# Reordering of the operand-split passes and load semaphores around the patch embedding, value and router matmuls, and a new engine for part of the second layer norm

A Trainium2 kernel in raw Bass, reviewed for correctness before it was run.

## The reference

~~~python
import numpy as np
import jax
import jax.numpy as jnp
def _softmax(x, axis=-1):
    return jax.nn.softmax(x, axis=axis)
def _gelu(x):
    return jax.nn.gelu(x, approximate=True)
def _silu(x):
    return jax.nn.silu(x)
def _sigmoid(x):
    return jax.nn.sigmoid(x)
def _layernorm(x, axis=-1, eps=1e-05):
    m = jnp.mean(x, axis=axis, keepdims=True)
    v = jnp.var(x, axis=axis, keepdims=True)
    return (x - m) / jnp.sqrt(v + eps)
def _scatter_add(tgt, idx, src, axis=0):
    return tgt.at[idx].add(src)
def _segment_sum(src, seg, n):
    return jax.ops.segment_sum(src, seg, n)
kernel_name = 'mk_vit_tower_d1_tok_img1024_r4_658b71'
def setup_inputs(seed: int=0):
    np.random.seed(seed)
    _w = jnp.asarray
    def _rec_inputs():
        import jax
        import jax.numpy as jnp
        _rk = jax.random.key(seed)
        x = 7.57192e-06 + 1.00007 * jax.random.normal(jax.random.fold_in(_rk, 1), (32, 3, 64, 64), jnp.float32)
        return x
    x = _rec_inputs()
    def _L0_tok_setup():
        import jax, jax.numpy as jnp
        import numpy as np
        IMG = 224
        PATCH = 16
        C_IN = 3
        D = 256
        B = 64
        PATCH_DIM = C_IN * PATCH * PATCH
        key = jax.random.key(seed)
        k1, k2, k3 = jax.random.split(key, 3)
        x = jax.random.normal(k1, (B, C_IN, IMG, IMG), dtype=jnp.float32)
        W = jax.random.normal(k2, (D, PATCH_DIM), dtype=jnp.float32) * (1.0 / np.sqrt(PATCH_DIM))
        b = jax.random.normal(k3, (D,), dtype=jnp.float32) * 0.02
        return {'x': x, 'W': W, 'b': b}
    _L0_tok_all = _L0_tok_setup()
    _L0_tok_in = {k: v for k, v in _L0_tok_all.items() if k in ('W', 'b')}
    del _L0_tok_all
    def _L0_attn_setup():
        import jax, jax.numpy as jnp
        import numpy as np
        EMB, HEADS, HIDDEN = (256, 16, 64)
        BS, N = (2, 512)
        key = jax.random.key(seed)
        ks = jax.random.split(key, 7)
        s_in = 1.0 / np.sqrt(EMB)
        s_u = 1.0 / np.sqrt(HEADS * HIDDEN)
        return {'x': jax.random.normal(ks[0], (BS, N, EMB), dtype=jnp.float32), 'w_q': jax.random.uniform(ks[1], (EMB, HEADS * HIDDEN), jnp.float32, -s_in, s_in), 'w_k': jax.random.uniform(ks[2], (EMB, HEADS * HIDDEN), jnp.float32, -s_in, s_in), 'w_v': jax.random.uniform(ks[3], (EMB, HEADS * HIDDEN), jnp.float32, -s_in, s_in), 'w_u': jax.random.uniform(ks[4], (HEADS * HIDDEN, EMB), jnp.float32, -s_u, s_u), 'b_u': jax.random.uniform(ks[5], (EMB,), jnp.float32, -s_u, s_u)}
    _L0_attn_all = _L0_attn_setup()
    _L0_attn_in = {k: v for k, v in _L0_attn_all.items() if k in ('w_q', 'w_k', 'w_v', 'w_u', 'b_u')}
    del _L0_attn_all
    def _L0_ffn_setup():
        import jax, jax.numpy as jnp
        import numpy as np
        H = 256
        E = 32
        I = 128
        TOP_K = 6
        IS = 256
        NORM_MIN = 1e-12
        B, S = (2, 256)
        key = jax.random.key(seed)
        ks = jax.random.split(key, 8)
        sc = 0.02
        return {'hidden_states': jax.random.normal(ks[0], (B, S, H), jnp.float32), 'router_weight': jax.random.normal(ks[1], (E, H), jnp.float32) * sc, 'e_score_bias': jnp.zeros((E,), jnp.float32), 'gate_up_proj': jax.random.normal(ks[2], (E, 2 * I, H), jnp.float32) * sc, 'down_proj': jax.random.normal(ks[3], (E, H, I), jnp.float32) * sc, 'shared_gate_w': jax.random.normal(ks[4], (IS, H), jnp.float32) * sc, 'shared_up_w': jax.random.normal(ks[5], (IS, H), jnp.float32) * sc, 'shared_down_w': jax.random.normal(ks[6], (H, IS), jnp.float32) * sc}
    _L0_ffn_all = _L0_ffn_setup()
    _L0_ffn_in = {k: v for k, v in _L0_ffn_all.items() if k in ('router_weight', 'e_score_bias', 'gate_up_proj', 'down_proj', 'shared_gate_w', 'shared_up_w', 'shared_down_w')}
    del _L0_ffn_all
    return {'x': x, 'L0_tok_W': _L0_tok_in['W'], 'L0_tok_b': _L0_tok_in['b'], 'L0_attn_w_q': _L0_attn_in['w_q'], 'L0_attn_w_k': _L0_attn_in['w_k'], 'L0_attn_w_v': _L0_attn_in['w_v'], 'L0_attn_w_u': _L0_attn_in['w_u'], 'L0_attn_b_u': _L0_attn_in['b_u'], 'L0_ffn_router_weight': _L0_ffn_in['router_weight'], 'L0_ffn_e_score_bias': _L0_ffn_in['e_score_bias'], 'L0_ffn_gate_up_proj': _L0_ffn_in['gate_up_proj'], 'L0_ffn_down_proj': _L0_ffn_in['down_proj'], 'L0_ffn_shared_gate_w': _L0_ffn_in['shared_gate_w'], 'L0_ffn_shared_up_w': _L0_ffn_in['shared_up_w'], 'L0_ffn_shared_down_w': _L0_ffn_in['shared_down_w']}
def reference(x, L0_tok_W, L0_tok_b, L0_attn_w_q, L0_attn_w_k, L0_attn_w_v, L0_attn_w_u, L0_attn_b_u, L0_ffn_router_weight, L0_ffn_e_score_bias, L0_ffn_gate_up_proj, L0_ffn_down_proj, L0_ffn_shared_gate_w, L0_ffn_shared_up_w, L0_ffn_shared_down_w):
    import jax
    import jax.numpy as jnp
    def _L0_tok_ref(x, W, b):
        import jax, jax.numpy as jnp
        import numpy as np
        IMG = 224
        PATCH = 16
        C_IN = 3
        D = 256
        B = 64
        PATCH_DIM = C_IN * PATCH * PATCH
        Bx, C, H, Wd = x.shape
        p = PATCH
        Hp, Wp = (H // p, Wd // p)
        patches = x.reshape(Bx, C, Hp, p, Wp, p).transpose(0, 2, 3, 1, 4, 5)
        patches = patches.reshape(Bx, -1, PATCH_DIM)
        return jnp.einsum('bnp,dp->bnd', patches, W) + b
    def _L0_attn_ref(x, w_q, w_k, w_v, w_u, b_u):
        import jax, jax.numpy as jnp
        import numpy as np
        EMB, HEADS, HIDDEN = (256, 16, 64)
        BS, N = (2, 512)
        bs, n, emb = x.shape
        h, hd = (HEADS, HIDDEN)
        q = (x @ w_q).reshape(bs, n, h, hd)
        k = (x @ w_k).reshape(bs, n, h, hd)
        v = (x @ w_v).reshape(bs, n, h, hd)
        scale = 1.0 / jnp.sqrt(jnp.asarray(hd, dtype=x.dtype))
        q = q * scale
        k = k * scale
        dot = jnp.einsum('bqhd,bkhd->bhqk', q, k)
        causal = jnp.tril(jnp.ones((n, n), dtype=bool))
        dot = jnp.where(causal, dot, jnp.asarray(-jnp.inf, dtype=dot.dtype))
        att = jax.nn.softmax(dot, axis=-1)
        out = jnp.einsum('bhqk,bkhd->bqhd', att, v).reshape(bs, n, h * hd)
        return out @ w_u + b_u
    def _L0_ffn_ref(hidden_states, router_weight, e_score_bias, gate_up_proj, down_proj, shared_gate_w, shared_up_w, shared_down_w):
        import jax, jax.numpy as jnp
        import numpy as np
        H = 256
        E = 32
        I = 128
        TOP_K = 6
        IS = 256
        NORM_MIN = 1e-12
        B, S = (2, 256)
        b, s, h = hidden_states.shape
        x = hidden_states.reshape(-1, h)
        T = x.shape[0]
        shared_out = jax.nn.silu(x @ shared_gate_w.T) * (x @ shared_up_w.T) @ shared_down_w.T
        xf = x.astype(jnp.float32)
        router_logits = xf @ router_weight.T
        routing_weights = jax.nn.softmax(router_logits, axis=-1)
        corrected = routing_weights + e_score_bias
        _, top_idx = jax.lax.top_k(corrected, TOP_K)
        top_w = jnp.take_along_axis(routing_weights, top_idx, axis=-1)
        top_w = top_w / jnp.clip(top_w.sum(axis=-1, keepdims=True), NORM_MIN)
        top_w = top_w.astype(x.dtype)
        combine = jnp.zeros((T, E), x.dtype).at[jnp.arange(T)[:, None], top_idx].add(top_w)
        gu = jnp.einsum('th,eih->tei', x, gate_up_proj)
        gate, up = jnp.split(gu, 2, axis=-1)
        hmid = jax.nn.silu(gate) * up
        y = jnp.einsum('tei,ehi->teh', hmid, down_proj)
        out = jnp.einsum('teh,te->th', y, combine) + shared_out
        return out.reshape(b, s, h)
    h = _L0_tok_ref(x, L0_tok_W, L0_tok_b)
    h = h + _L0_attn_ref(_layernorm(h, axis=-1), L0_attn_w_q, L0_attn_w_k, L0_attn_w_v, L0_attn_w_u, L0_attn_b_u)
    h = h + _L0_ffn_ref(_layernorm(h, axis=-1), L0_ffn_router_weight, L0_ffn_e_score_bias, L0_ffn_gate_up_proj, L0_ffn_down_proj, L0_ffn_shared_gate_w, L0_ffn_shared_up_w, L0_ffn_shared_down_w)
    return h
_drawn_inputs = setup_inputs
def setup_inputs(seed=0):
    import zlib
    import numpy as np
    out = dict(_drawn_inputs(seed))
    spreads = {'L0_ffn_e_score_bias': (0.0, 0.8)}
    factors = {'L0_attn_w_q': 8.0,
     'L0_attn_w_k': 8.0,
     'L0_attn_b_u': 3.118,
     'L0_ffn_router_weight': 8.0,
     'L0_ffn_gate_up_proj': 8.0,
     'L0_ffn_down_proj': 8.0,
     'L0_ffn_shared_gate_w': 3.419,
     'L0_ffn_shared_up_w': 3.426,
     'L0_ffn_shared_down_w': 3.409}
    for name, (base, spread) in spreads.items():
        noise = np.random.default_rng([zlib.crc32(name.encode()), seed]).standard_normal(out[name].shape)
        drawn = base * np.exp(spread * noise) if base else spread * noise
        out[name] = jnp.asarray(drawn.astype(out[name].dtype))
    for name, factor in factors.items():
        out[name] = (out[name] * factor).astype(out[name].dtype)
    return out
~~~

## The kernel before

This version passed the check below.

Parts that the change does not touch are left out, as marked.

~~~python
from contextlib import ExitStack
import concourse.bass as bass
from concourse import mybir
P = 128
F32 = mybir.dt.float32
F32R = mybir.dt.float32r
I32 = mybir.dt.int32
U32 = mybir.dt.uint32
ALU = mybir.AluOpType
ACT = mybir.ActivationFunctionType
AX_X = mybir.AxisListType.X
BANK = 512
BLOCK = 32
SEQ = 16
HEAD = 64
TOP_K = 6
LN_EPS = 1e-5
NORM_MIN = 1e-12
MASKED = -3.0e38
OUTDONE = 3.0e38
MASK_COPIES = 8
LIST = 52
CTL_N = LIST
C_IDENT = 0
C_MASK = C_IDENT + P
C_IOTA = C_MASK + MASK_COPIES * BLOCK
C_BEFORE = C_IOTA + 32
C_SLOT = C_BEFORE + 32
C_NUMBER = C_SLOT + LIST
C_ONE = C_NUMBER + 1
C_COLS = C_ONE + 1
def vit_block(nc, xp_d, w_tok_d, b_tok_d, wq_d, wk_d, wv_d, wu_d, bu_d, router_d, ebias_d, experts_d,
              consts_d, out_d):
    KP = xp_d.shape[0]
    T = xp_d.shape[2]
    NT = T // P
    D = w_tok_d.shape[2]
    KD = D // P
    DA = wq_d.shape[2]
    NG = DA // P
    NITEM = experts_d.shape[0]
    E = router_d.shape[2]
    SHARED = NITEM - E
    LAST = 2
    EARLY = 4
    SPREAD = 2
    GU = KD * 2 * P
    ITEM = GU + D
    RAW = 4
    PEEL = SHARED + EARLY
    SPAN = 16
    SCORE_SCALE = 1.0 / HEAD
    comb_d = nc.dram_tensor("combine_rows", [E, T], F32, kind="Internal").ap()
    with ExitStack() as ctx:
        def sb(name, shape, dt=F32):
            return ctx.enter_context(nc.sbuf_tensor(name, shape, dt))
        def sem(name):
            return ctx.enter_context(nc.semaphore(name))
        ps = [ctx.enter_context(nc.psum_tensor(f"bank{i}", [P, BANK], F32)) for i in range(2)]
        score_ps = [ctx.enter_context(nc.psum_tensor(f"score_ps{i}", [P, 2 * BANK], F32)) for i in range(2)]
        ps += [ctx.enter_context(nc.psum_tensor(f"bank{i}", [P, BANK], F32)) for i in range(6, 8)]
# ... lines 62 to 110 left out
        stats = sb("stats", [P, NT, 6])
        mv = sb("mv", [P, NT, 2])
        std = sb("std", [P, NT + 1])
        rstd = sb("rstd", [P, NT])
        q_t = sb("q_t", [P, 2, T])
        k_t = sb("k_t", [P, 2, T])
# ... lines 117 to 126 left out
        o_lo = sb("o_lo", [P, NG, T], F32R)
        xp_hi = o_hi[:, :, :].rearrange("p g n -> p (g n)")[:, 0:KP * T].rearrange("p (c n) -> p c n", c=KP)
        xp_lo = o_lo[:, :, :].rearrange("p g n -> p (g n)")[:, 0:KP * T].rearrange("p (c n) -> p c n", c=KP)
        wt_hi = wu_hi[:, 0:KP, :]
        wt_lo = wu_lo[:, 0:KP, :]
        xp3 = xp[:, :].rearrange("p (c n) -> p c n", c=KP)
        rl = sb("rl", [P, NT, E])
        re_ = sb("re", [P, NT, E])
# ... lines 135 to 141 left out
        r4 = sb("r4", [P, 6, NT])
        active = sb("active", [E, 1])
        pos = sb("pos", [E, 1])
        b8 = sb("b8", [1, 8])
        bi8 = sb("bi8", [1, 8], U32)
        bif = sb("bif", [1, 8])
        early_row = sb("early_row", [1, EARLY, E])
        early_col = sb("early_col", [E, EARLY])
        early_sel = sb("early_sel", [E, SPREAD, P])
        late = sb("late", [E, 1])
        place = sb("place", [E, LIST])
        ctl = sb("ctl", [1, CTL_N + 1], I32)
        o_sb = v_sb[:, 1, 0:KD * T].rearrange("p (k n) -> p k n", k=KD)
        logits_t = v_sb[0:E, 2, 0:T]
        comb_t = v_sb[0:E, 2, T:2 * T]
        tok_in = [sem(f"tok_in{c}") for c in range(KP)]
        const_in = sem("const_in")
        bias_in = sem("bias_in")
        ebias_in = sem("ebias_in")
        small_in = sem("small_in")
        warm_ok = sem("warm_ok")
        rt_zero = sem("rt_zero")
        one_ok = sem("one_ok")
        eps_ok = sem("eps_ok")
        b_hi_ok = sem("b_hi_ok")
        b_lo_ok = sem("b_lo_ok")
        tok_hi_ok = sem("tok_hi_ok")
        tok_lo_ok = sem("tok_lo_ok")
        early_ok = sem("early_ok")
        row_ok = sem("row_ok")
        col_mm = sem("col_mm")
# ... lines 173 to 183 left out
        var_ok = sem("var_ok")
        std_ok = sem("std_ok")
        xn_ready = sem("xn_ready")
        xt_ps = sem("xt_ps")
        xt_hi_ok = sem("xt_hi_ok")
        xt_lo_ok = sem("xt_lo_ok")
        w_hi_v = sem("w_hi_v")
        w_hi_ok = sem("w_hi_ok")
# ... lines 192 to 202 left out
        q_mm = sem("q_mm")
        k_mm = sem("k_mm")
        q_ok = sem("q_ok")
        k_ok = sem("k_ok")
        sc_mm = sem("sc_mm")
        sc_out = sem("sc_out")
        sc_sub = sem("sc_sub")
        pr_ok = sem("pr_ok")
        pt_zero = sem("pt_zero")
        pt_ok = sem("pt_ok")
        pv_mm = sem("pv_mm")
        o_hi_ok = sem("o_hi_ok")
        o_full_ok = sem("o_full_ok")
        o_lo_ok = sem("o_lo_ok")
        o_lo_last = sem("o_lo_last")
        inverse_ok = sem("inverse_ok")
        xn_first = sem("xn_first")
        xt_full_ok = sem("xt_full_ok")
        xt_lo_first = sem("xt_lo_first")
        hb_ok = sem("hb_ok")
        u_mm = sem("u_mm")
        step = sem("step")
        rt_mm = sem("rt_mm")
        rt_sub = sem("rt_sub")
        rt_exp = sem("rt_exp")
        chosen_ok = sem("chosen_ok")
        comb_ok = sem("comb_ok")
        ct_mm = sem("ct_mm")
        cnt_mm = sem("cnt_mm")
        ct_ok = sem("ct_ok")
        act_ok = sem("act_ok")
        pos_mm = sem("pos_mm")
# ... lines 235 to 252 left out
        def gate_bank(j):
            return banks[0 if j % 2 == 0 else 6]
        def up_bank(j):
            return banks[1 if j % 2 == 0 else 7]
        U_BANK = [6, 7, 0, 1]
        X1_BANK = [4, 5, 6, 7]
        X2_BANK = [2, 3, 6, 7]
        def v_bank(t, half):
            return 2 * half + t % 2
        block = ctx.enter_context(nc.Block())
        @block.sync
        def _(sp):
            sp.dma_start(b_tok[:, :], b_tok_d).then_inc(bias_in, 16)
            sp.dma_start(e_bias[:, :], ebias_d.broadcast_to([P, E])).then_inc(ebias_in, 16)
            for c in range(KP):
                sp.dma_start(xp[:, c * T:(c + 1) * T], xp_d[c]).then_inc(tok_in[c], 16)
                sp.dma_start(w_tok[:, c, :], w_tok_d[c]).then_inc(tok_in[c], 16)
            for i, w in enumerate((wv_d, wq_d, wk_d)):
                sp.dma_start(stage3[:, i], w.rearrange("k p n -> p k n")).then_inc(w_in[i], 16)
                if i == 0:
                    sp.dma_start(consts[:, :], consts_d).then_inc(const_in, 16)
            sp.dma_start(b_u[:, :], bu_d.broadcast_to([P, D])).then_inc(small_in, 16)
            sp.dma_start(rt_raw[:, :, :], router_d.rearrange("k p n -> p k n")).then_inc(small_in, 16)
            for half in range(2):
                sp.wait_ge(w_lo_v[half], 1)
            sp.dma_start(wu_raw, wu_d.rearrange("g p n -> p g n")).then_inc(wu_in, 16)
            sp.wait_ge(tok_lo_ok, 2 * KP)
            def load_weights(e, b):
                sp.dma_start(raw[:, b, :], experts_d[bass.ds(e, 1)].rearrange("e p n -> (e p) n")
                             ).then_inc(raw_in[b], 16)
            for j in range(SHARED):
                sp.dma_start(raw[:, j, :], experts_d[E + j]).then_inc(raw_in[j], 16)
# ... lines 285 to 317 left out
            sp.wait_ge(stored, 16 * KD)
        @block.tensor
        def _(pe):
            def keep_warm(count, bank):
                for _ in range(count):
                    pe.matmul(banks[bank], warm[:, 0:P], warm[:, :], start=True, stop=True)
            pe.wait_ge(warm_ok, 1)
            keep_warm(6, 7)
            pe.wait_ge(b_hi_ok, 1)
            pe.wait_ge(one_ok, 2)
            for t in range(NT):
                pe.matmul(banks[t][:, 0:D], one_r[:, :], b_hi[:, :], start=True, stop=False)
            pe.wait_ge(b_lo_ok, 1)
            for t in range(NT):
                pe.matmul(banks[t][:, 0:D], one_r[:, :], b_lo[:, :], start=False, stop=False)
            keep_warm(2, 7)
            for c in range(KP):
                pe.wait_ge(tok_hi_ok, 2 * c + 2)
                for p in range(3):
                    if p == 1:
                        pe.wait_ge(tok_lo_ok, 2 * c + 1)
                    if p == 2:
                        pe.wait_ge(tok_lo_ok, 2 * c + 2)
                    for t in range(NT):
                        mm = pe.matmul(banks[t][:, 0:D], (xp_hi, xp_hi, xp_lo)[p][:, c, t * P:(t + 1) * P],
                                       (wt_hi, wt_lo, wt_hi)[p][:, c, :], start=False,
                                       stop=(c == KP - 1 and p == 2))
                        if c == KP - 1 and p == 2:
                            mm.then_inc(tok_mm, 1)
            def transpose_tile(nth, t, bank):
                if nth == 1 and t < 2:
                    pe.wait_ge(xn_first, t + 1)
                else:
                    pe.wait_ge(xn_ready, nth * (NT - 2) + t + 1)
                for k in range(KD):
                    mm = pe.transpose(banks[bank][:, k * P:(k + 1) * P], xn[:, t, k * P:(k + 1) * P], ident)
                mm.then_inc(xt_ps, 1)
            def value_half(t, half):
                pe.wait_ge(xt_hi_ok, t + 1)
                pe.wait_ge(xt_lo_ok, t + 1)
                if t >= 2:
                    pe.wait_ge(v_ok_a if half == 0 else v_ok_v, t - 1)
                else:
                    pe.wait_ge(h_ready, v_bank(t, half) + 1)
                cols = slice(half * BANK, (half + 1) * BANK)
                for i in range(3 * KD):
                    k, p = i // 3, i % 3
                    xs = (xt_hi, xt_hi, xt_lo)[p][:, k, t * P:(t + 1) * P]
                    ws = (w_hi3, w_lo3, w_hi3)[p][:, 0, k, cols]
                    mm = pe.matmul(banks[v_bank(t, half)], xs, ws, start=(i == 0), stop=(i == 3 * KD - 1))
                mm.then_inc(v_mm_a if half == 0 else v_mm_v, 1)
            pe.wait_ge(row_ok, 1)
            for i in range(EARLY):
                mm = pe.matmul(banks[7][0:E, i:i + 1], early_row[:, i, :], one_row[:, 0:1], start=True, stop=True)
            mm.then_inc(col_mm, 1)
            pe.wait_ge(const_in, 16)
            keep_warm(6, 6)
            transpose_tile(0, 0, X1_BANK[0])
            keep_warm(2, 6)
            transpose_tile(0, 1, X1_BANK[1])
            keep_warm(1, 6)
            pe.wait_ge(w_hi_v, 1)
            pe.wait_ge(w_lo_v[0], 1)
# ... lines 381 to 392 left out
            def project(g, which, bank, done):
                cols = slice(g * P, (g + 1) * P)
                for i in range(3 * KD):
                    k, p = i // 3, i % 3
                    ws = (w_hi3, w_hi3, w_lo3)[p][:, which, k, cols]
                    xs = (xt_hi, xt_lo, xt_hi)[p][:, k, :]
                    mm = pe.matmul(banks[bank], ws, xs, start=(i == 0), stop=(i == 3 * KD - 1))
                mm.then_inc(done, 1)
            def scores(g):
                pe.wait_ge(q_ok, g + 1)
                pe.wait_ge(k_ok, g + 1)
                if g < 2:
                    pe.wait_ge(v_ok_a, NT)
                    pe.wait_ge(v_ok_v, NT)
                else:
                    pe.wait_ge(sc_out, g - 1)
                for t in range(NT):
                    for a in range(2):
                        rows = slice(HEAD * a, HEAD * (a + 1))
                        mm = pe.matmul(score_ps[g % 2][:, (a * NT + t) * P:(a * NT + t + 1) * P],
                                       q_t[rows, g % 2, t * P:(t + 1) * P],
                                       k_t[rows, g % 2, t * P:(t + 1) * P], start=True, stop=True)
                mm.then_inc(sc_mm, 1)
            def values(g):
                pe.wait_ge(pt_ok, g + 1)
                if g < 2:
                    pe.wait_ge(xt_lo_ok, NT)
                else:
                    pe.wait_ge(o_full_ok, g - 1)
                for a in range(2):
                    for t in range(NT):
                        mm = pe.matmul(banks[4 + g % 2][HEAD * a:HEAD * (a + 1), t * P:(t + 1) * P],
                                       v_sb[:, t, (2 * g + a) * HEAD:(2 * g + a + 1) * HEAD],
                                       p_t[:, g % 2, a * NT + t, :], start=True, stop=True)
                mm.then_inc(pv_mm, 1)
            def output(g, tiles=range(NT)):
                pe.wait_ge(o_hi_ok, g + 1)
# ... lines 430 to 435 left out
                for t in tiles:
# ... lines 437 to 441 left out
                    if g == NG - 1:
                        mm.then_inc(u_mm, 1)
            pe.wait_ge(w_hi_ok, 2)
            pe.wait_ge(w_lo_q, 1)
# ... lines 446 to 484 left out
            pe.wait_ge(sc_out, NG)
            keep_warm(3, 3)
            for t in range(NT):
                output(NG - 1, [t])
            keep_warm(1, 3)
            pe.wait_ge(o_lo_last, LAST)
            def add_residual(t):
                pe.wait_ge(h2_ok, t + 1)
                for k in range(KD):
                    pe.matmul(banks[4 + k][:, t * P:(t + 1) * P], h[:, t, k * P:(k + 1) * P], ident,
                              start=(t == 0), stop=False, skip_group_check=True)
            add_residual(0)
            add_residual(1)
            keep_warm(1, 3)
            add_residual(2)
            transpose_tile(1, 0, X2_BANK[0])
            add_residual(3)
            transpose_tile(1, 1, X2_BANK[1])
            keep_warm(2, 0)
            transpose_tile(1, 2, X2_BANK[2])
            keep_warm(2, 0)
            transpose_tile(1, 3, X2_BANK[3])
            keep_warm(3, 0)
            pe.wait_ge(rt_hi_ok, 1)
            pe.wait_ge(rt_lo_ok, 1)
            pe.wait_ge(xt_hi_ok, 2 * NT)
            pe.wait_ge(xt_lo_first, 2)
            pe.wait_ge(xt_lo_ok, 2 * NT - 2)
            for i in range(3 * KD):
                k, p = i // 3, i % 3
                mm = pe.matmul(banks[2], (rt_hi, rt_hi, rt_lo)[p][:, k, :], (xt_hi, xt_lo, xt_hi)[p][:, k, :],
                               start=(i == 0), stop=(i == 3 * KD - 1))
            mm.then_inc(rt_mm, 1)
            def half_item(j, b, half, bank, done):
                for i in range(3 * KD):
                    k, p = i // 3, i % 3
                    at = k * 2 * P + half * P
                    ws = (ex_hi, ex_hi, ex_lo)[p][:, b % 2, at:at + P]
                    xs = (xt_hi, xt_lo, xt_hi)[p][:, k, :]
                    mm = pe.matmul(bank, ws, xs, start=(i == 0), stop=(i == 3 * KD - 1))
                mm.then_inc(done, 1)
            def gate(j, b):
                pe.wait_ge(gu_hi_ok, j + 1)
                pe.wait_ge(gu_lo_ok, j + 1)
                if not (type(j) is int and j < 2):
                    pe.wait_ge(silu_ok, j - 1)
                half_item(j, b, 0, gate_bank(b), gate_mm)
            def up(j, b):
                if not (type(j) is int and j < 2):
                    pe.wait_ge(hm_ok, j - 1)
                half_item(j, b, 1, up_bank(b), up_mm)
            def down(j, b):
# ... lines 537 to 539 left out
                for p in range(3):
                    if p == 2:
                        pe.wait_ge(hm_lo_ok, j + 1)
                    for m in range(KD):
                        ws = (ex_hi, ex_lo, ex_hi)[p][:, b % 2, GU + m * P:GU + (m + 1) * P]
                        hs = (hm_hi, hm_hi, hm_lo)[p][:, b % 2, :]
                        mm = pe.matmul(banks[4 + m], ws, hs, start=False, stop=(p == 2),
                                       skip_group_check=True)
                mm.then_inc(down_mm, 1)
            gate(0, 0)
            pe.wait_ge(lt_ok, 1)
            for t in range(NT):
                mm = pe.transpose(banks[3][:, t * E:(t + 1) * E], logits_t[:, t * P:(t + 1) * P],
                                  consts[0:E, C_IDENT:C_IDENT + E])
            mm.then_inc(lt_mm, 1)
            up(0, 0)
            gate(1, 1)
            up(1, 1)
            pe.wait_ge(chosen_ok, 1)
            for t in range(NT):
                mm = pe.matmul(banks[2][0:E, 0:1], chosen[:, t, :], one_col, start=(t == 0), stop=(t == NT - 1))
            mm.then_inc(cnt_mm, 1)
            gate(2, 2)
            pe.wait_ge(act_ok, 1)
# ... lines 564 to 571 left out
            for t in range(NT):
                mm = pe.transpose(banks[3][0:E, t * P:(t + 1) * P], comb[:, t, :], ident)
            mm.then_inc(ct_mm, 1)
            gate(3, 3)
            down(1, 1)
# ... lines 577 to 595 left out
                                with pe.If(n > first + i + (b - PEEL)):
                                    gate(j, r)
                                    up(j, r)
                                with pe.If(n > first + i + (b - PEEL - 1)):
                                    down(j - 1, (r - 1) % RAW)
                            pe.nop()
        @block.scalar
        def _(act):
            def split_hi(dst, src, done):
                nc.scalar.activation(dst, src, ACT.Copy).then_inc(done, 1)
            act.wait_ge(bias_in, 16)
            split_hi(b_hi[:, :], b_tok[:, :], b_hi_ok)
            act.wait_ge(one_ok, 1)
            split_hi(one_r[:, :], one_row[:, :], one_ok)
            for c in range(KP):
                act.wait_ge(tok_in[c], 32)
                split_hi(wt_hi[:, c, :], w_tok[:, c, :], tok_hi_ok)
                split_hi(xp_hi[:, c, :], xp3[:, c, :], tok_hi_ok)
            def root_table():
                nc.scalar.activation(std[:, NT:NT + 1], eps_col, ACT.Sqrt)
            act.wait_ge(eps_ok, 1)
            root_table()
            def root(nth, t):
                act.wait_ge(var_ok, nth * NT + t + 1)
                nc.scalar.activation(std[:, t:t + 1], mv[:, t, 1:2], ACT.Sqrt, bias=eps_col).then_inc(std_ok, 1)
            def xt_high(nth, t, bank):
                act.wait_ge(xt_ps, nth * NT + t + 1)
                src = banks[bank][:, 0:D].rearrange("p (k n) -> p k n", k=KD)
                if nth == 1 and t < 2:
                    nc.scalar.activation(xt_full[:, t], src, ACT.Copy).then_inc(xt_full_ok, 1)
                split_hi(xt_hi[:, :, t * P:(t + 1) * P], src, xt_hi_ok)
            def h_copy(t):
                act.wait_ge(xn_ready, t + 1)
                nc.scalar.activation(h[:, t, :], banks[t][:, 0:D], ACT.Copy).then_inc(h_ready, 1)
            def wv_high(half):
                act.wait_ge(w_in[0], 16)
                cols = slice(half * BANK, (half + 1) * BANK)
                split_hi(w_hi3[:, 0, :, cols], stage3[:, 0, :, cols], w_hi_v)
            wv_high(0)
            wv_high(1)
# ... lines 636 to 650 left out
            act.wait_ge(w_in[1], 16)
            split_hi(w_hi3[:, 1], stage3[:, 1], w_hi_ok)
            act.wait_ge(w_in[2], 16)
            split_hi(w_hi3[:, 2], stage3[:, 2], w_hi_ok)
            xt_high(0, 3, X1_BANK[3])
            for t in range(1, NT):
# ... lines 657 to 766 left out
        def _(pool):
            pool.memset(p_t[:, :, :, :], 0.0).then_inc(pt_zero, 1)
            def split_lo(dst, src, hi, done):
                pool.tensor_tensor(dst, src, hi.bitcast(F32), ALU.subtract).then_inc(done, 1)
            for w in (rt_hi, rt_lo):
                ins = pool.memset(w[:, :, :].bitcast(F32), 0.0)
            ins.then_inc(rt_zero, 1)
            pool.wait_ge(w_hi_v, 2)
            second = slice(BANK, 2 * BANK)
            split_lo(w_lo3[:, 0, :, second], stage3[:, 0, :, second], w_hi3[:, 0, :, second], w_lo_v[1])
            pool.wait_ge(w_hi_ok, 1)
            split_lo(w_lo3[:, 1], stage3[:, 1], w_hi3[:, 1], w_lo_q)
            pool.wait_ge(rt_hi_ok, 1)
            split_lo(rt_lo[:, :, 0:E], rt_raw[:, :, :], rt_hi[:, :, 0:E], rt_lo_ok)
            pool.wait_ge(small_in, 32)
            for t in range(NT):
                pool.wait_ge(h_ready, t + 1)
                pool.tensor_tensor(h[:, t, :], h[:, t, :], b_u[:, :], ALU.add).then_inc(hb_ok, 1)
            for g in range(NG):
                pool.wait_ge(wu_hi_ok, g + 1)
                split_lo(wu_lo[:, g, :], wu_raw[:, g, :], wu_hi[:, g, :], wu_lo_ok)
                if 1 <= g <= NG - LAST:
                    pool.wait_ge(o_hi_ok, g)
                    split_lo(o_lo[:, g - 1, :], o_full[:, (g - 1) % 2, :], o_hi[:, g - 1, :], o_lo_ok)
            for r in range(2):
                pool.wait_ge(inverse_ok, r + 1)
                pool.tensor_scalar(xn[:, r, :], h[:, r, :], mv[:, r, 0:1], rstd[:, r:r + 1],
                                   ALU.subtract, ALU.mult).then_inc(xn_first, 1)
            for r in range(2):
                pool.wait_ge(xt_hi_ok, NT + r + 1)
                pool.wait_ge(xt_full_ok, r + 1)
                cols = slice(r * P, (r + 1) * P)
                split_lo(xt_lo[:, :, cols], xt_full[:, r], xt_hi[:, :, cols], xt_lo_first)
            def gate_up_low(j, b):
                pool.wait_ge(gu_hi_ok, j + 1)
                split_lo(ex_lo[:, b % 2, 0:GU], raw[:, b, 0:GU], ex_hi[:, b % 2, 0:GU], gu_lo_ok)
            def down_low(j, b):
                pool.wait_ge(dn_hi_ok, j + 1)
                split_lo(ex_lo[:, b % 2, GU:ITEM], raw[:, b, GU:ITEM], ex_hi[:, b % 2, GU:ITEM], dn_lo_ok)
            gate_up_low(0, 0)
            for j in range(1, PEEL):
                if j < 3:
                    down_low(j - 1, (j - 1) % RAW)
                    gate_up_low(j, j % RAW)
                else:
                    gate_up_low(j, j % RAW)
                    down_low(j - 1, (j - 1) % RAW)
            down_low(PEEL - 1, (PEEL - 1) % RAW)
            pool.wait_ge(ctl_ok, 1)
            n = pool.value_load(ctl[0:1, CTL_N:CTL_N + 1], min_val=TOP_K - EARLY, max_val=E)
            with pool.Fori(PEEL, PEEL + E, SPAN) as first:
                with pool.If(n > first + (-PEEL)):
                    with pool.Fori(0, SPAN, RAW) as i:
                        with pool.If(n > first + i + (-PEEL)):
                            for b in range(RAW):
                                with pool.If(n > first + i + (b - PEEL)):
                                    gate_up_low(first + i + b, (PEEL + b) % RAW)
                                    down_low(first + i + b, (PEEL + b) % RAW)
                            pool.nop()
        @block.vector
        def _(dve):
# ... lines 828 to 834 left out
            def settle():
                dve.wait_ge(step, steps[0])
            def tt(out, a, b, op):
                return dve.tensor_tensor(out, a, b, op)
            dve.memset(warm[:, :], 0.0).then_inc(warm_ok, 1)
            dve.memset(one_row[:, :], 1.0).then_inc(one_ok, 1)
            dve.memset(eps_col, LN_EPS).then_inc(eps_ok, 1)
            done(dve.memset(corr[:, :, E:], OUTDONE))
            dve.wait_ge(ebias_in, 16)
            done(dve.max(b8[:, :], e_bias[0:1, :]))
            settle()
            dve.max_index(bi8[:, :], b8[:, :], e_bias[0:1, :]).then_inc(early_ok, 1)
            dve.wait_ge(early_ok, 1)
            done(dve.tensor_copy(bif[:, :], bi8[:, :]))
            dve.wait_ge(b_hi_ok, 1)
            tt(b_lo[:, :], b_tok[:, :], b_hi[:, :].bitcast(F32), ALU.subtract).then_inc(b_lo_ok, 1)
            for c in range(KP):
                dve.wait_ge(tok_hi_ok, 2 * c + 1)
                tt(wt_lo[:, c, :], w_tok[:, c, :], wt_hi[:, c, :].bitcast(F32), ALU.subtract).then_inc(tok_lo_ok, 1)
                dve.wait_ge(tok_hi_ok, 2 * c + 2)
                tt(xp_lo[:, c, :], xp3[:, c, :], xp_hi[:, c, :].bitcast(F32), ALU.subtract).then_inc(tok_lo_ok, 1)
            dve.wait_ge(const_in, 16)
            settle()
            for i in range(EARLY):
                ins = dve.tensor_scalar(early_row[:, i, :], iota, bif[:, i:i + 1], None, ALU.is_equal)
            ins.then_inc(row_ok, 1)
            dve.wait_ge(w_hi_v, 1)
            first = slice(0, BANK)
            tt(w_lo3[:, 0, :, first], stage3[:, 0, :, first], w_hi3[:, 0, :, first].bitcast(F32),
               ALU.subtract).then_inc(w_lo_v[0], 1)
            def summary(nth, t):
                need(stat[nth, t])
                dve.bn_aggr(mv[:, t, :], stats[:, t, :]).then_inc(var_ok, 1)
            def invert(nth, t):
                dve.wait_ge(std_ok, nth * NT + t + 1)
                inverse[nth, t] = done(dve.reciprocal(rstd[:, t:t + 1], std[:, t:t + 1]))
            def normalise(nth, t, src):
                need(inverse[nth, t])
                dve.tensor_scalar(xn[:, t, :], src, mv[:, t, 0:1], rstd[:, t:t + 1],
                                  ALU.subtract, ALU.mult).then_inc(xn_ready, 1)
            stat, inverse = {}, {}
            def xt_low(nth, t, bank):
                dve.wait_ge(xt_hi_ok, nth * NT + t + 1)
                cols = slice(t * P, (t + 1) * P)
                src = banks[bank][:, 0:D].rearrange("p (k n) -> p k n", k=KD)
                tt(xt_lo[:, :, cols], src, xt_hi[:, :, cols].bitcast(F32), ALU.subtract).then_inc(xt_lo_ok, 1)
            def first_norm(t, part):
                src = banks[t][:, 0:D]
                if part == 0:
                    dve.wait_ge(tok_mm, t + 1)
                    stat[0, t] = done(dve.bn_stats(stats[:, t, :], src))
                elif part == 1:
                    summary(0, t)
                elif part == 2:
                    invert(0, t)
                elif part == 3:
                    normalise(0, t, src)
                else:
                    xt_low(0, t, X1_BANK[t])
            for t, part in ((0, 0), (0, 1), (1, 0), (0, 2), (1, 1), (0, 3), (2, 0), (1, 2), (2, 1), (1, 3),
                            (0, 4), (3, 0), (2, 2), (2, 3), (3, 1), (1, 4), (3, 2), (3, 3)):
                first_norm(t, part)
            dve.wait_ge(col_mm, 1)
            done(dve.tensor_copy(early_col[:, :], banks[7][0:E, 0:EARLY]))
# ... lines 899 to 911 left out
            dve.wait_ge(w_hi_ok, 2)
            tt(w_lo3[:, 2], stage3[:, 2], w_hi3[:, 2].bitcast(F32), ALU.subtract).then_inc(w_lo_k, 1)
            for t in range(2, NT):
                v_copy(t)
            def o_low(g):
                dve.wait_ge(o_hi_ok, g + 1)
                tt(o_lo[:, g, :], banks[4 + g % 2], o_hi[:, g, :].bitcast(F32), ALU.subtract).then_inc(o_lo_last, 1)
            dve.wait_ge(const_in, 16)
            dve.wait_ge(pt_zero, 1)
            for g in range(NG):
# ... lines 922 to 925 left out
                for r in range(P // BLOCK):
                    part = slice(r * BLOCK, (r + 1) * BLOCK)
                    ins = dve.scalar_tensor_tensor(out=sc[part], in0=src[part, :, part], scalar=SCORE_SCALE,
                                                   in1=mask8[part], op0=ALU.mult, op1=ALU.add)
                ins.then_inc(sc_out, 1)
                settle()
                dve.wait_ge(sc_out, g + 1)
                done(dve.tensor_reduce(mx[:, :], sc[:, :, :], AX_X, ALU.max))
                settle()
                tt(sc[:, :, :], sc[:, :, :], mx[:, :].unsqueeze(2).broadcast_to([P, A8, BLOCK]),
                   ALU.subtract).then_inc(sc_sub, 1)
                if g == NG - 1:
                    o_low(g - 1)
                dve.wait_ge(pr_ok, g + 1)
                done(dve.tensor_reduce(sm[:, :], pr[:, g % 2], AX_X, ALU.add))
                settle()
                done(dve.reciprocal(ri[:, :], sm[:, :]))
                settle()
                done(tt(pn[:, :, :], pr[:, g % 2], ri[:, :].unsqueeze(2).broadcast_to([P, A8, BLOCK]), ALU.mult))
                settle()
                if g >= 2:
                    dve.wait_ge(pv_mm, g - 1)
                for r in range(P // BLOCK):
                    part = slice(r * BLOCK, (r + 1) * BLOCK)
                    ins = dve.transpose(p_t[part, g % 2, :, part], pn[part])
                ins.then_inc(pt_ok, 1)
            o_low(NG - 1)
            def second_norm(t, part):
                src = h[:, t, :]
                if part == 0:
                    dve.wait_ge(u_mm, t + 1)
                    dve.wait_ge(hb_ok, t + 1)
                    tt(src, banks[U_BANK[t]][:, 0:D], src, ALU.add).then_inc(h2_ok, 1)
                elif part == 1:
                    dve.wait_ge(h2_ok, t + 1)
                    stat[1, t] = done(dve.bn_stats(stats[:, t, :], src))
                elif part == 2:
                    summary(1, t)
                elif part == 3 and t < 2:
                    dve.wait_ge(std_ok, NT + t + 1)
                    dve.reciprocal(rstd[:, t:t + 1], std[:, t:t + 1]).then_inc(inverse_ok, 1)
                elif part == 3:
                    invert(1, t)
                elif part == 4:
                    normalise(1, t, src)
                else:
                    xt_low(1, t, X2_BANK[t])
            for t, part in ((0, 0), (1, 0), (0, 1), (2, 0), (0, 2), (1, 1), (0, 3), (1, 2), (2, 1),
                            (1, 3), (3, 0), (2, 2), (3, 1), (2, 3), (3, 2), (2, 4), (3, 3), (3, 4),
                            (2, 5), (3, 5)):
                second_norm(t, part)
            def h_make(j, b, row=None):
                dve.wait_ge(silu_ok, j + 1)
                act_g = gate_act[:, b % 2, :]
                if row is not None:
                    tt(act_g, act_g, row, ALU.mult).then_inc(gc_ok, 1)
                    dve.wait_ge(gc_ok, j - SHARED + 1)
                dve.wait_ge(up_mm, j + 1)
                if not (type(j) is int and j < 2):
                    dve.wait_ge(hm_hi_ok, j - 1)
                    dve.wait_ge(hm_lo_ok, j - 1)
                tt(h_mid[:, b % 2, :], up_bank(b), act_g, ALU.mult).then_inc(hm_ok, 1)
            def h_low(j, b):
                if not (type(j) is int and j < 2):
                    dve.wait_ge(down_mm, j - 1)
                dve.wait_ge(hm_hi_ok, j + 1)
                tt(hm_lo[:, b % 2, :], h_mid[:, b % 2, :], hm_hi[:, b % 2, :].bitcast(F32),
                   ALU.subtract).then_inc(hm_lo_ok, 1)
            def over_experts(x):
                return x.unsqueeze(2).broadcast_to([P, NT, E])
# ... lines 996 to 998 left out
            settle()
            tt(rl[:, :, :], logits, over_experts(r4[:, 0, :]), ALU.subtract).then_inc(rt_sub, 1)
            dve.wait_ge(rt_exp, 1)
            done(dve.tensor_reduce(r4[:, 1, :], re_[:, :, :], AX_X, ALU.add))
            settle()
            done(dve.reciprocal(r4[:, 2, :], r4[:, 1, :]))
            settle()
            done(tt(rw[:, :, :], re_[:, :, :], over_experts(r4[:, 2, :]), ALU.mult))
            settle()
            done(tt(corr[:, :, 0:E], rw[:, :, :], e_bias[:, :].unsqueeze(1).broadcast_to([P, NT, E]), ALU.add))
            settle()
            for t in range(NT):
# ... lines 1011 to 1019 left out
            dve.wait_ge(cnt_mm, 1)
            dve.tensor_scalar(active[:, :], banks[2][0:E, 0:1], 1.0, late[:, :], ALU.min, ALU.mult).then_inc(act_ok, 1)
            settle()
            done(dve.tensor_reduce(r4[:, 3, :], picked[:, :, :], AX_X, ALU.add))
# ... lines 1024 to 1030 left out
            settle()
            tt(comb[:, :, :], picked[:, :, :], over_experts(r4[:, 5, :]), ALU.mult).then_inc(comb_ok, 1)
            dve.wait_ge(act_ok, 1)
            dve.tensor_scalar(place[:, :], slots, pos[:, :], active[:, :], ALU.is_equal,
                              ALU.mult).then_inc(place_ok, 1)
            h_make(1, 1)
            dve.wait_ge(list_mm, 1)
# ... lines 1038 to 1064 left out
def _constants():
# ... lines 1066 to 1071 left out
    c[:, C_MASK:C_MASK + MASK_COPIES * BLOCK] = np.tile(np.where(seen, 0.0, MASKED), (1, MASK_COPIES))
# ... lines 1073 to 1078 left out
def kernel(x, L0_tok_W, L0_tok_b, L0_attn_w_q, L0_attn_w_k, L0_attn_w_v, L0_attn_w_u, L0_attn_b_u,
# ... lines 1080 to 1118 left out
    args = [nc.dram_tensor(k, a.shape, F32, kind="ExternalInput").ap() for k, a in arrays.items()]
    out = nc.dram_tensor("out_t", (d // P, P, patches.shape[0]), F32, kind="ExternalOutput").ap()
# ... lines 1121 to 1125 left out
~~~

## The change

The change lets work start as soon as its own operands exist. Each patch chunk and each embedding-weight chunk gets its own DMA semaphore, so the scalar engine can round the patches before the weights land, and the three-pass products take their operands in that new order. The value and router products run both passes on the high part of the activations first and wait for the low part only before the last pass. The second layer norm of tiles 0 and 1 moves from GpSimd to the vector engine, which drops two semaphores and a cross-engine hop.

~~~diff
--- before.py
+++ after.py
@@ -153,9 +153,10 @@
         ctl = sb("ctl", [1, CTL_N + 1], I32)
         o_sb = v_sb[:, 1, 0:KD * T].rearrange("p (k n) -> p k n", k=KD)
         logits_t = v_sb[0:E, 2, 0:T]
         comb_t = v_sb[0:E, 2, T:2 * T]
-        tok_in = [sem(f"tok_in{c}") for c in range(KP)]
+        patches_in = [sem(f"patches_in{c}") for c in range(KP)]
+        w_tok_in = [sem(f"w_tok_in{c}") for c in range(KP)]
         const_in = sem("const_in")
         bias_in = sem("bias_in")
         ebias_in = sem("ebias_in")
         small_in = sem("small_in")
@@ -214,10 +215,8 @@
         o_hi_ok = sem("o_hi_ok")
         o_full_ok = sem("o_full_ok")
         o_lo_ok = sem("o_lo_ok")
         o_lo_last = sem("o_lo_last")
-        inverse_ok = sem("inverse_ok")
-        xn_first = sem("xn_first")
         xt_full_ok = sem("xt_full_ok")
         xt_lo_first = sem("xt_lo_first")
         hb_ok = sem("hb_ok")
         u_mm = sem("u_mm")
@@ -264,10 +263,10 @@
         def _(sp):
             sp.dma_start(b_tok[:, :], b_tok_d).then_inc(bias_in, 16)
             sp.dma_start(e_bias[:, :], ebias_d.broadcast_to([P, E])).then_inc(ebias_in, 16)
             for c in range(KP):
-                sp.dma_start(xp[:, c * T:(c + 1) * T], xp_d[c]).then_inc(tok_in[c], 16)
-                sp.dma_start(w_tok[:, c, :], w_tok_d[c]).then_inc(tok_in[c], 16)
+                sp.dma_start(xp[:, c * T:(c + 1) * T], xp_d[c]).then_inc(patches_in[c], 16)
+                sp.dma_start(w_tok[:, c, :], w_tok_d[c]).then_inc(w_tok_in[c], 16)
             for i, w in enumerate((wv_d, wq_d, wk_d)):
                 sp.dma_start(stage3[:, i], w.rearrange("k p n -> p k n")).then_inc(w_in[i], 16)
                 if i == 0:
                     sp.dma_start(consts[:, :], consts_d).then_inc(const_in, 16)
@@ -329,40 +328,38 @@
                 pe.matmul(banks[t][:, 0:D], one_r[:, :], b_hi[:, :], start=True, stop=False)
             pe.wait_ge(b_lo_ok, 1)
             for t in range(NT):
                 pe.matmul(banks[t][:, 0:D], one_r[:, :], b_lo[:, :], start=False, stop=False)
-            keep_warm(2, 7)
+            keep_warm(1, 7)
             for c in range(KP):
                 pe.wait_ge(tok_hi_ok, 2 * c + 2)
                 for p in range(3):
                     if p == 1:
                         pe.wait_ge(tok_lo_ok, 2 * c + 1)
                     if p == 2:
                         pe.wait_ge(tok_lo_ok, 2 * c + 2)
                     for t in range(NT):
-                        mm = pe.matmul(banks[t][:, 0:D], (xp_hi, xp_hi, xp_lo)[p][:, c, t * P:(t + 1) * P],
-                                       (wt_hi, wt_lo, wt_hi)[p][:, c, :], start=False,
+                        mm = pe.matmul(banks[t][:, 0:D], (xp_hi, xp_lo, xp_hi)[p][:, c, t * P:(t + 1) * P],
+                                       (wt_hi, wt_hi, wt_lo)[p][:, c, :], start=False,
                                        stop=(c == KP - 1 and p == 2))
                         if c == KP - 1 and p == 2:
                             mm.then_inc(tok_mm, 1)
             def transpose_tile(nth, t, bank):
-                if nth == 1 and t < 2:
-                    pe.wait_ge(xn_first, t + 1)
-                else:
-                    pe.wait_ge(xn_ready, nth * (NT - 2) + t + 1)
+                pe.wait_ge(xn_ready, nth * NT + t + 1)
                 for k in range(KD):
                     mm = pe.transpose(banks[bank][:, k * P:(k + 1) * P], xn[:, t, k * P:(k + 1) * P], ident)
                 mm.then_inc(xt_ps, 1)
             def value_half(t, half):
                 pe.wait_ge(xt_hi_ok, t + 1)
-                pe.wait_ge(xt_lo_ok, t + 1)
                 if t >= 2:
                     pe.wait_ge(v_ok_a if half == 0 else v_ok_v, t - 1)
                 else:
                     pe.wait_ge(h_ready, v_bank(t, half) + 1)
                 cols = slice(half * BANK, (half + 1) * BANK)
                 for i in range(3 * KD):
-                    k, p = i // 3, i % 3
+                    p, k = i // KD, i % KD
+                    if i == 2 * KD:
+                        pe.wait_ge(xt_lo_ok, t + 1)
                     xs = (xt_hi, xt_hi, xt_lo)[p][:, k, t * P:(t + 1) * P]
                     ws = (w_hi3, w_lo3, w_hi3)[p][:, 0, k, cols]
                     mm = pe.matmul(banks[v_bank(t, half)], xs, ws, start=(i == 0), stop=(i == 3 * KD - 1))
                 mm.then_inc(v_mm_a if half == 0 else v_mm_v, 1)
@@ -507,13 +504,14 @@
             keep_warm(3, 0)
             pe.wait_ge(rt_hi_ok, 1)
             pe.wait_ge(rt_lo_ok, 1)
             pe.wait_ge(xt_hi_ok, 2 * NT)
-            pe.wait_ge(xt_lo_first, 2)
-            pe.wait_ge(xt_lo_ok, 2 * NT - 2)
             for i in range(3 * KD):
-                k, p = i // 3, i % 3
-                mm = pe.matmul(banks[2], (rt_hi, rt_hi, rt_lo)[p][:, k, :], (xt_hi, xt_lo, xt_hi)[p][:, k, :],
+                p, k = i // KD, i % KD
+                if i == 2 * KD:
+                    pe.wait_ge(xt_lo_first, 2)
+                    pe.wait_ge(xt_lo_ok, 2 * NT - 2)
+                mm = pe.matmul(banks[2], (rt_hi, rt_lo, rt_hi)[p][:, k, :], (xt_hi, xt_hi, xt_lo)[p][:, k, :],
                                start=(i == 0), stop=(i == 3 * KD - 1))
             mm.then_inc(rt_mm, 1)
             def half_item(j, b, half, bank, done):
                 for i in range(3 * KD):
@@ -607,11 +605,12 @@
             split_hi(b_hi[:, :], b_tok[:, :], b_hi_ok)
             act.wait_ge(one_ok, 1)
             split_hi(one_r[:, :], one_row[:, :], one_ok)
             for c in range(KP):
-                act.wait_ge(tok_in[c], 32)
+                act.wait_ge(patches_in[c], 16)
+                split_hi(xp_hi[:, c, :], xp3[:, c, :], tok_hi_ok)
+                act.wait_ge(w_tok_in[c], 16)
                 split_hi(wt_hi[:, c, :], w_tok[:, c, :], tok_hi_ok)
-                split_hi(xp_hi[:, c, :], xp3[:, c, :], tok_hi_ok)
             def root_table():
                 nc.scalar.activation(std[:, NT:NT + 1], eps_col, ACT.Sqrt)
             act.wait_ge(eps_ok, 1)
             root_table()
@@ -788,12 +787,8 @@
                 if 1 <= g <= NG - LAST:
                     pool.wait_ge(o_hi_ok, g)
                     split_lo(o_lo[:, g - 1, :], o_full[:, (g - 1) % 2, :], o_hi[:, g - 1, :], o_lo_ok)
             for r in range(2):
-                pool.wait_ge(inverse_ok, r + 1)
-                pool.tensor_scalar(xn[:, r, :], h[:, r, :], mv[:, r, 0:1], rstd[:, r:r + 1],
-                                   ALU.subtract, ALU.mult).then_inc(xn_first, 1)
-            for r in range(2):
                 pool.wait_ge(xt_hi_ok, NT + r + 1)
                 pool.wait_ge(xt_full_ok, r + 1)
                 cols = slice(r * P, (r + 1) * P)
                 split_lo(xt_lo[:, :, cols], xt_full[:, r], xt_hi[:, :, cols], xt_lo_first)
@@ -849,11 +844,11 @@
             dve.wait_ge(b_hi_ok, 1)
             tt(b_lo[:, :], b_tok[:, :], b_hi[:, :].bitcast(F32), ALU.subtract).then_inc(b_lo_ok, 1)
             for c in range(KP):
                 dve.wait_ge(tok_hi_ok, 2 * c + 1)
+                tt(xp_lo[:, c, :], xp3[:, c, :], xp_hi[:, c, :].bitcast(F32), ALU.subtract).then_inc(tok_lo_ok, 1)
+                dve.wait_ge(tok_hi_ok, 2 * c + 2)
                 tt(wt_lo[:, c, :], w_tok[:, c, :], wt_hi[:, c, :].bitcast(F32), ALU.subtract).then_inc(tok_lo_ok, 1)
-                dve.wait_ge(tok_hi_ok, 2 * c + 2)
-                tt(xp_lo[:, c, :], xp3[:, c, :], xp_hi[:, c, :].bitcast(F32), ALU.subtract).then_inc(tok_lo_ok, 1)
             dve.wait_ge(const_in, 16)
             settle()
             for i in range(EARLY):
                 ins = dve.tensor_scalar(early_row[:, i, :], iota, bif[:, i:i + 1], None, ALU.is_equal)
@@ -960,19 +955,16 @@
                     dve.wait_ge(h2_ok, t + 1)
                     stat[1, t] = done(dve.bn_stats(stats[:, t, :], src))
                 elif part == 2:
                     summary(1, t)
-                elif part == 3 and t < 2:
-                    dve.wait_ge(std_ok, NT + t + 1)
-                    dve.reciprocal(rstd[:, t:t + 1], std[:, t:t + 1]).then_inc(inverse_ok, 1)
                 elif part == 3:
                     invert(1, t)
                 elif part == 4:
                     normalise(1, t, src)
                 else:
                     xt_low(1, t, X2_BANK[t])
-            for t, part in ((0, 0), (1, 0), (0, 1), (2, 0), (0, 2), (1, 1), (0, 3), (1, 2), (2, 1),
-                            (1, 3), (3, 0), (2, 2), (3, 1), (2, 3), (3, 2), (2, 4), (3, 3), (3, 4),
+            for t, part in ((0, 0), (1, 0), (0, 1), (2, 0), (0, 2), (1, 1), (0, 3), (1, 2), (0, 4), (2, 1),
+                            (1, 3), (3, 0), (1, 4), (2, 2), (3, 1), (2, 3), (3, 2), (2, 4), (3, 3), (3, 4),
                             (2, 5), (3, 5)):
                 second_norm(t, part)
             def h_make(j, b, row=None):
                 dve.wait_ge(silu_ok, j + 1)
~~~

## The check

The check is the build for the chip, then a run in the instruction-level simulator with its race detector on. The run must end, and the outputs must be finite and agree with the reference within bounds. The ways it can end:

A. it passes
B. a data race: two accesses to the same memory (SBUF, PSUM or DRAM) that nothing orders, a PSUM bank conflict among them
C. a semaphore race: a wait that different increments can meet, or an increment or clear that is not ordered with a wait and can change what the wait sees
D. deadlock or hang: instructions wait on each other for ever, whether the build finds the cycle, the simulator stops, or the run times out
E. NaN or inf turns up in an output or on the way
F. wrong values: finite, but they differ from the reference by more than the check allows
G. a read of memory that was never written or still holds another tile's data, or an access out of bounds
H. the build refuses the kernel: no space, an operand or instruction that the hardware rules do not allow, or a check of the builder such as low-precision accumulation
I. the chip stops the program with an error

## The review, before the run

**Second norm, tiles 0 and 1 (most rewired).** `xn_ready` now gets four increments from `first_norm` and four from `second_norm`, all from the vector engine, in the order (0,4), (1,4), (2,4), (3,4). `pe.wait_ge(xn_ready, nth * NT + t + 1)` asks for 5, 6, 7, 8, which match. `h_copy` waits for 1 to 4, as before.

The operands of the moved `normalise` are ordered:
- `rstd` comes from `invert`, whose `done(...)` value is awaited by `need(inverse[nth, t])`. The Trainium skill's VectorE page says same-engine read-after-write needs such a semaphore.
- `mv` is ordered through `var_ok`, the scalar square root, and `std_ok`.
- `h` is ordered by the `h2_ok` wait in part 1.
- Overwriting `xn[:, 0:2]` after the first transposes is ordered by `u_mm`, which PE raises long after them.

**Deadlock.** The vector engine has no explicit wait on the outcome of a second-pass transpose until (2,5). Both (0,4) and (1,4) precede (2,3). (3,0), which gives the `h2_ok` of 4 that `add_residual(3)` needs, precedes it too. So even if the unseen scalar code runs `xt_high(1,0)` and `xt_high(1,1)` before `root(1,2)`, everything those need has already been issued. `u_mm` does not depend on `xn`.

**GpSimd after the removal.** It now goes straight to `wait_ge(xt_hi_ok, NT + r + 1)`. That is later in the chain than `inverse_ok`: vector, PE transpose, scalar, GpSimd. Overwriting the first-pass `xt_lo`, and later `ex_lo`, is therefore ordered at least as strongly as before.

**Embedding.**
- The scalar engine raises `tok_hi_ok` to 2c+1 after `xp_hi` and to 2c+2 after `wt_hi`.
- The vector engine waits 2c+1 for `xp_lo` and 2c+2 for `wt_lo`.
- PE waits `tok_lo_ok` 2c+1 before `xp_lo·wt_hi` and 2c+2 before `xp_hi·wt_lo`. All three programs changed consistently.
- Each DMA semaphore has one DMA and a wait for 16, so no partial count can satisfy it.
- `sp.wait_ge(tok_lo_ok, 2 * KP)` still covers all reads of `xp` and `w_tok`.
- The last pass now reads `wt_lo` and `xp_hi` (aliases of `wu_lo` and `o_hi`). GpSimd writes `wu_lo[:, g]` only after `wu_hi_ok`, and writing `wu_hi[:, g]` already had to follow the final read of `wt_hi`, in the same last pass. `o_hi` is written much later.

**`value_half`.** With KD = 2, `i == 2 * KD` is 4, exactly the first `xt_lo` operand. The four earlier matmuls need `xt_hi`, `w_hi`, `w_lo` and a free bank.
- Bank release is `h_ready >= v_bank + 1` for t < 2. `h_copy` itself waits `xn_ready`, so both readers of the bank are done.
- For t ≥ 2 it is `v_ok_a` or `v_ok_v`.
- The `xt_lo_ok` wait still happens before the function ends, so later PE code inherits the same ordering, including the transpose into bank 7.

**Router.** Bank 2 also holds transpose (1,0). Its only reader is the scalar engine, and `xt_hi_ok >= 2 * NT` precedes the first matmul. The vector engine reads banks 6 and 7 in `xt_low`; `gate(1,1)` and `up(1,1)` come after the deferred `xt_lo_ok` wait. The Trainium skill's PSUM page makes two engines' accesses to one bank and quadrant at the same time a collision; none opens here.

**Accumulation flags.** The first matmul still carries `start` and the last `stop`, with no other group opened between. `keep_warm(1, 7)` only removes one zero product.

**Numerics.** The three products are the same in another order. A top-6 flip would need a near tie at rounding level.

**Build.** The net change is KP − 2 = 4 more semaphores with KP = 6. A leftover use of `tok_in`, `inverse_ok` or `xn_first` in unseen lines would be a name error, but the diff replaces every visible use.

**Least trust:** the second-norm interleaving, because the scalar engine's order of `root(1,t)` and `xt_high(1,t)` is not shown. The order above tolerates the plausible arrangements.

Chances: A 0.92, B 0.03, C 0.01, D 0.015, E 0.002, F 0.01, G 0.003, H 0.009, I 0.001.

Forecast: A.

## The result

The version passed the check.

## Why

The run shows only the pass. The reasons below come from the printed code. Versions with a slip are not run.

**Load semaphores.** The scalar engine can now round a chunk's patches before that chunk's embedding weights have landed. It waits `act.wait_ge(patches_in[c], 16)`, and `patches_in[c]` belongs to one DMA. Lowering the wait on the old shared `tok_in[c]` from 32 to 16 would not have done the same. The Trainium skill's page "DMA: Bandwidth & Descriptors" says that two DMAs in flight on one semaphore can fill a count between them, so 16 would not have proved that the patches had landed.

**Embedding order, three engines.** With KP = 6, each chunk raises `tok_hi_ok` twice and `tok_lo_ok` twice.
- Scalar: `xp_hi` gives 2c+1 and `wt_hi` gives 2c+2.
- Vector: it waits for 2c+1 before `xp_lo` and for 2c+2 before `wt_lo`.
- PE: it waits for `tok_lo_ok` 2c+1 before `xp_lo` and for 2c+2 before `wt_lo`.

The counts are the old ones; only their meaning changed. Swapping the PE tuples alone would have let pass 1 read `xp_lo` when only `wt_lo` was ready.

**Reuse of `wt_lo`.** It aliases `wu_lo` and is now read in the last pass. On GpSimd, `pool.wait_ge(h_ready, t + 1)` runs for all four tiles before the loop that writes `wu_lo`. `h_ready` follows `xn_ready`, which follows `tok_mm`, which is raised in the last pass. All embedding matmuls are therefore done first.

**`xn_ready`.** The vector engine now raises it four times in each norm. The second-norm list contains (0, 4), (1, 4), (2, 4), (3, 4) in that order, so `nth * NT + t + 1` waits for 5 to 8. With the old `nth * (NT - 2) + t + 1`, tile 0 would have waited for 3. The first norm had already met that count, so PE could have transposed an `xn` not yet rewritten. Running (1, 4) before (0, 4) would have paired count 5 with the wrong tile.

**Second norm, values and progress.** Each `normalise` needs the reciprocal through `need(inverse[nth, t])`, and (0, 3) and (1, 3) stand earlier in the list. The overwrite of `xn` tile 0 comes after `dve.wait_ge(u_mm, t + 1)` in (0, 0), and PE raises `u_mm` after the first transposes. The vector engine's first explicit wait on the outcome of a second-norm transpose is at (2, 5), after all four `normalise` calls. If the scalar engine runs `xt_high(1, 0)` and `xt_high(1, 1)` before `root(1, 2)`, then (2, 3) already depends on those two transposes through `std_ok`; what they need from the vector engine, (0, 4), (1, 4) and (3, 0), stands before (2, 3).

**Deferred waits.** With KD = 2, `i == 2 * KD` is 4. In both loops `p` becomes 2 exactly there, and in both tuples `xt_lo` stands only at `p` = 2. In the router the tuples had to change for this. With the old `(xt_hi, xt_lo, xt_hi)` and the new index, `xt_lo` would have been read at i = 2, before its wait. `xt_lo_ok` reaches 4 + 2 = 6 = `2 * NT - 2`, and GpSimd raises `xt_lo_first` twice.

**GpSimd.** Its second-norm part now starts at `pool.wait_ge(xt_hi_ok, NT + r + 1)`. That count follows the PE transpose of the new `xn`, and PE reaches that transpose after the first-norm readers of `xt_lo`.

The evidence does not settle whether the new order is faster. It also does not show the scalar engine's order of `root(1, t)` and `xt_high(1, t)`, which lies in lines left out.

## On a chip

Nothing shown ran on a chip. The pass leaves open whether the chip's rounding of the high and low parts, summed in the new order, keeps the same top-six choice for a token near a tie, and whether the earlier starts save time. This rests on the code and on nothing measured.

## The review in hindsight

The forecast was right. The deciding step was counting `xn_ready` over both norms ("asks for 5, 6, 7, 8, which match") together with checking that scalar, vector and PE all took the new operand order.

One argument was weaker than the code allowed. For `wt_lo` the review went through `wu_hi_ok` and inferred that "writing `wu_hi[:, g]` already had to follow the final read of `wt_hi`". That leans on lines that are left out and on the earlier version's pass. A printed line closes the point directly: GpSimd runs `pool.wait_ge(h_ready, t + 1)` for every tile before it writes any `wu_lo`.

The review named the scalar engine's order as the least trusted place. It then showed that (0,4), (1,4) and (3,0) all precede (2,3), so that even scalar code running `xt_high(1,0)` and `xt_high(1,1)` before `root(1,2)` would find what it needs already issued, and the missing lines mattered little.

## What to carry to other kernels

When operand passes are reordered, a counting semaphore can keep its numbers while their meaning changes, so check that every producer and every consumer swapped together. When a wait moves inside a loop, work out the first index that reads the guarded operand, from the index formula and the operand tuple together. When work moves to another engine and its semaphore is merged into an existing one, recount every increment in issue order and every wait on it. To start after the first of two DMAs that are in flight together, give each its own semaphore, because a partial count on a shared one does not tell which bytes have landed.
